# Cut the plain second-layer positions from two to one, with PSUM banks, bias adds, weight sums and stores rearranged to match

A Trainium2 kernel in raw Bass, reviewed for correctness before it was run.

## The reference

~~~python
import numpy as np
import jax
import jax.numpy as jnp
def _softmax(x, axis=-1):
    return jax.nn.softmax(x, axis=axis)
def _gelu(x):
    return jax.nn.gelu(x, approximate=True)
def _silu(x):
    return jax.nn.silu(x)
def _sigmoid(x):
    return jax.nn.sigmoid(x)
def _layernorm(x, axis=-1, eps=1e-05):
    m = jnp.mean(x, axis=axis, keepdims=True)
    v = jnp.var(x, axis=axis, keepdims=True)
    return (x - m) / jnp.sqrt(v + eps)
def _scatter_add(tgt, idx, src, axis=0):
    return tgt.at[idx].add(src)
def _segment_sum(src, seg, n):
    return jax.ops.segment_sum(src, seg, n)
kernel_name = 'mk_flamingo_gated_d1_seqx_r2_5f55a1'
def setup_inputs(seed: int=0):
    np.random.seed(seed)
    _w = jnp.asarray
    def _rec_inputs():
        import jax
        import jax.numpy as jnp
        _rk = jax.random.key(seed)
        x = -0.000125 + 0.9999 * jax.random.normal(jax.random.fold_in(_rk, 1), (8, 512, 512), jnp.float32)
        _lenS = 512 - jax.random.randint(jax.random.fold_in(_rk, 7), (8,), 0, max(1, 512 // 4) + 1, jnp.int32)
        _lenS2 = 512 - jax.random.randint(jax.random.fold_in(_rk, 8), (8,), 0, max(1, 512 // 4) + 1, jnp.int32)
        _ctx_1024P = jax.random.normal(jax.random.fold_in(_rk, 11), (8, 16, 512), jnp.float32)
        _ctx_1024c = jax.random.dirichlet(jax.random.fold_in(_rk, 511), 0.3 * jnp.ones((16,), jnp.float32), (8, 512))
        _ctx_1024t = jnp.einsum('bsk,bkd->bsd', _ctx_1024c, _ctx_1024P)
        _ctx_1024t = _ctx_1024t * jax.lax.rsqrt(jnp.mean(jnp.square(_ctx_1024t)) + 1e-12) * 0.953939
        ctx_1024 = -1.52775e-05 + 0.999936 * (_ctx_1024t + 0.3 * jax.random.normal(jax.random.fold_in(_rk, 611), (8, 512, 512), jnp.float32))
        _g = jax.random.normal(jax.random.fold_in(_rk, 9001), (2, 1), jnp.float32)
        _g = jnp.sign(_g) * jnp.maximum(jnp.abs(_g), 1.0) + (_g == 0) * 1.0
        g_xattn = _g[0]
        g_ffn = _g[1]
        return (x, ctx_1024, g_xattn, g_ffn)
    x, ctx_1024, g_xattn, g_ffn = _rec_inputs()
    def _L0_xattn_setup():
        import jax, jax.numpy as jnp
        import numpy as np
        N_HEADS = 4
        IN_FEATURES = 512
        def _channel_attention(qm, km, vm, scale):
            b, n, c = qm.shape
            d = c // N_HEADS
            qh = qm.reshape(b, n, N_HEADS, d).transpose(0, 2, 3, 1)
            kh = km.reshape(b, n, N_HEADS, d).transpose(0, 2, 3, 1)
            vh = vm.reshape(b, n, N_HEADS, d).transpose(0, 2, 3, 1)
            scores = jnp.einsum('bhdn,bhen->bhde', qh, kh) * scale
            attn = jax.nn.softmax(scores, axis=-1)
            out = jnp.einsum('bhde,bhen->bhdn', attn, vh)
            return out.transpose(0, 3, 1, 2).reshape(b, n, c)
        key = jax.random.key(seed)
        ks = jax.random.split(key, 20)
        B, HW, C = (2, 8192, 512)
        inp = {'q': jax.random.normal(ks[0], (B, HW, C), dtype=jnp.float32), 'k': jax.random.normal(ks[1], (B, HW, C), dtype=jnp.float32), 'v': jax.random.normal(ks[2], (B, HW, C), dtype=jnp.float32)}
        names = ['wqg', 'bqg', 'wkg', 'bkg', 'wvg', 'bvg', 'wql', 'bql', 'wkl', 'bkl', 'wvl', 'bvl', 'wp', 'bp']
        for i, n in enumerate(names):
            inp[n] = jax.random.normal(ks[3 + i], (C,), dtype=jnp.float32)
        return inp
    _L0_xattn_all = _L0_xattn_setup()
    _L0_xattn_in = {k: v for k, v in _L0_xattn_all.items() if k in ('wqg', 'bqg', 'wkg', 'bkg', 'wvg', 'bvg', 'wql', 'bql', 'wkl', 'bkl', 'wvl', 'bvl', 'wp', 'bp')}
    del _L0_xattn_all
    def _L0_ffn_setup():
        import jax, jax.numpy as jnp
        import numpy as np
        QP = 127.0
        MIN_RANGE = 1e-06
        def _ste_round(x):
            return x + jax.lax.stop_gradient(jnp.round(x) - x)
        def _quant_per_tensor(x):
            scale = jnp.maximum(jnp.max(jnp.abs(x)), MIN_RANGE) / QP
            return (_ste_round(x / scale), scale)
        def _qlinear(x2d, w, b):
            xq, sx = _quant_per_tensor(x2d)
            wq, sw = _quant_per_tensor(w)
            out = jnp.matmul(xq, wq.T) + b[None, :]
            return out * (sw * sx)
        key = jax.random.key(seed)
        k = jax.random.split(key, 5)
        B, N, D, H = (8, 512, 512, 2048)
        return {'x': jax.random.normal(k[0], (B, N, D), dtype=jnp.float32), 'w1': jax.random.normal(k[1], (H, D), dtype=jnp.float32) * 0.02, 'b1': jax.random.normal(k[2], (H,), dtype=jnp.float32) * 0.02, 'w2': jax.random.normal(k[3], (D, H), dtype=jnp.float32) * 0.02, 'b2': jax.random.normal(k[4], (D,), dtype=jnp.float32) * 0.02}
    _L0_ffn_all = _L0_ffn_setup()
    _L0_ffn_in = {k: v for k, v in _L0_ffn_all.items() if k in ('w1', 'b1', 'w2', 'b2')}
    del _L0_ffn_all
    return {'x': x, 'ctx_1024': ctx_1024, 'g_xattn': g_xattn, 'g_ffn': g_ffn, 'L0_xattn_wqg': _L0_xattn_in['wqg'], 'L0_xattn_bqg': _L0_xattn_in['bqg'], 'L0_xattn_wkg': _L0_xattn_in['wkg'], 'L0_xattn_bkg': _L0_xattn_in['bkg'], 'L0_xattn_wvg': _L0_xattn_in['wvg'], 'L0_xattn_bvg': _L0_xattn_in['bvg'], 'L0_xattn_wql': _L0_xattn_in['wql'], 'L0_xattn_bql': _L0_xattn_in['bql'], 'L0_xattn_wkl': _L0_xattn_in['wkl'], 'L0_xattn_bkl': _L0_xattn_in['bkl'], 'L0_xattn_wvl': _L0_xattn_in['wvl'], 'L0_xattn_bvl': _L0_xattn_in['bvl'], 'L0_xattn_wp': _L0_xattn_in['wp'], 'L0_xattn_bp': _L0_xattn_in['bp'], 'L0_ffn_w1': _L0_ffn_in['w1'], 'L0_ffn_b1': _L0_ffn_in['b1'], 'L0_ffn_w2': _L0_ffn_in['w2'], 'L0_ffn_b2': _L0_ffn_in['b2']}
def reference(x, ctx_1024, g_xattn, g_ffn, L0_xattn_wqg, L0_xattn_bqg, L0_xattn_wkg, L0_xattn_bkg, L0_xattn_wvg, L0_xattn_bvg, L0_xattn_wql, L0_xattn_bql, L0_xattn_wkl, L0_xattn_bkl, L0_xattn_wvl, L0_xattn_bvl, L0_xattn_wp, L0_xattn_bp, L0_ffn_w1, L0_ffn_b1, L0_ffn_w2, L0_ffn_b2):
    import jax
    import jax.numpy as jnp
    def _L0_xattn_ref(q, k, v, wqg, bqg, wkg, bkg, wvg, bvg, wql, bql, wkl, bkl, wvl, bvl, wp, bp):
        import jax, jax.numpy as jnp
        import numpy as np
        N_HEADS = 4
        IN_FEATURES = 512
        def _channel_attention(qm, km, vm, scale):
            b, n, c = qm.shape
            d = c // N_HEADS
            qh = qm.reshape(b, n, N_HEADS, d).transpose(0, 2, 3, 1)
            kh = km.reshape(b, n, N_HEADS, d).transpose(0, 2, 3, 1)
            vh = vm.reshape(b, n, N_HEADS, d).transpose(0, 2, 3, 1)
            scores = jnp.einsum('bhdn,bhen->bhde', qh, kh) * scale
            attn = jax.nn.softmax(scores, axis=-1)
            out = jnp.einsum('bhde,bhen->bhdn', attn, vh)
            return out.transpose(0, 3, 1, 2).reshape(b, n, c)
        scale = IN_FEATURES ** (-0.5)
        att_global = _channel_attention(q * wqg + bqg, k * wkg + bkg, v * wvg + bvg, scale)
        att_local = _channel_attention(q * wql + bql, k * wkl + bkl, v * wvl + bvl, scale)
        att = att_global + att_local
        return 2.0 * att * wp + bp
    def _L0_ffn_ref(x, w1, b1, w2, b2):
        import jax, jax.numpy as jnp
        import numpy as np
        QP = 127.0
        MIN_RANGE = 1e-06
        def _ste_round(x):
            return x + jax.lax.stop_gradient(jnp.round(x) - x)
        def _quant_per_tensor(x):
            scale = jnp.maximum(jnp.max(jnp.abs(x)), MIN_RANGE) / QP
            return (_ste_round(x / scale), scale)
        def _qlinear(x2d, w, b):
            xq, sx = _quant_per_tensor(x2d)
            wq, sw = _quant_per_tensor(w)
            out = jnp.matmul(xq, wq.T) + b[None, :]
            return out * (sw * sx)
        B, N, D = x.shape
        h = _qlinear(x.reshape(-1, D), w1, b1)
        h = jax.nn.gelu(h, approximate=False)
        o = _qlinear(h, w2, b2)
        return o.reshape(B, N, -1)
    x = x + jnp.tanh(g_xattn[0]) * _L0_xattn_ref(_layernorm(x, axis=-1), ctx_1024, ctx_1024, L0_xattn_wqg, L0_xattn_bqg, L0_xattn_wkg, L0_xattn_bkg, L0_xattn_wvg, L0_xattn_bvg, L0_xattn_wql, L0_xattn_bql, L0_xattn_wkl, L0_xattn_bkl, L0_xattn_wvl, L0_xattn_bvl, L0_xattn_wp, L0_xattn_bp)
    x = x + jnp.tanh(g_ffn[0]) * _L0_ffn_ref(_layernorm(x, axis=-1), L0_ffn_w1, L0_ffn_b1, L0_ffn_w2, L0_ffn_b2)
    return x
_drawn_inputs = setup_inputs
def setup_inputs(seed=0):
    import zlib
    import numpy as np
    out = dict(_drawn_inputs(seed))
    spreads = {}
    factors = {}
    for name, (base, spread) in spreads.items():
        noise = np.random.default_rng([zlib.crc32(name.encode()), seed]).standard_normal(out[name].shape)
        drawn = base * np.exp(spread * noise) if base else spread * noise
        out[name] = jnp.asarray(drawn.astype(out[name].dtype))
    for name, factor in factors.items():
        out[name] = (out[name] * factor).astype(out[name].dtype)
    return out
~~~

## The kernel before

This version passed the check below.

Parts that the change does not touch are left out, as marked.

~~~python
from contextlib import ExitStack
import concourse.bass as bass
from concourse import mybir
P = 128
F32 = mybir.dt.float32
BF16 = mybir.dt.bfloat16
F16 = mybir.dt.float16
I16 = mybir.dt.int16
ALU = mybir.AluOpType
ACT = mybir.ActivationFunctionType
AX = mybir.AxisListType
EPS = 1e-5
QP = 127.0
MIN_RANGE = 1e-6
MAGIC = 12582912.0
def gated_xattn_ffn(nc, x, ctx, ctxT, gates, cols, turned, b2, rows, blocks, w1T, w2T, out):
    B, N, D = x.shape
    HID = w1T.shape[1]
    NH = D // P
    NT = N // P
    KH = HID // P
    T = B * NT
    SCALE = float(D) ** -0.5
    PIECES = 8
    PW = NH * HID // PIECES
    SLOTS = 3
    CH = 4
    CW = KH // CH * N
    SPILLED = B - SLOTS
    MAXIMA = B * CH - 2 + 2 * KH // CH
    PAIR = 2 * P + 1
    PLAIN = 2
    HK = KH // 2
    HN = N // 2
    assert (B, N, D, HID) == (8, 512, 512, 2048)
    x_v = x.rearrange("b (p i) d -> b p i d", i=NT)
    ctx_v = ctx.rearrange("b (p i) d -> b p i d", i=NT)
    out_v = out.rearrange("b (p i) d -> b p i d", i=NT)
    w1_v = w1T.rearrange("(k p) (a n) -> p k a n", p=P, a=PIECES // NH)
    w2_v = w2T.rearrange("(q k p) n -> q p k n", p=P, q=PIECES)
    spill = nc.dram_tensor("spilled_hidden", (SPILLED * CH, P, CW), F32, kind="Internal").ap()
    with ExitStack() as es:
        def sb(name, shape, dt):
            return es.enter_context(nc.sbuf_tensor(name, shape, dt))
        def sem(name):
            return es.enter_context(nc.semaphore(name))
        X = sb("X", [P, B, NT, D], F32)
# ... lines 48 to 83 left out
        RUNS = NT * NH // 2 - 1
# ... lines 85 to 115 left out
        WQ, BQ, WV, BV = \
            [[colv[:, (4 * g + c) * NH:(4 * g + c + 1) * NH] for g in range(2)] for c in range(4)]
        WP = colv[:, 8 * NH:9 * NH]
        B1 = colv[:, 9 * NH:9 * NH + KH]
        PS = es.enter_context(nc.psum_tensor("PS", [P, 8, 512], F32))
# ... lines 121 to 127 left out
        OUT_BANK = [0, 1, 6, 7]
        def spread(bank):
            return PS[:, bank, 0:P]
        H_BANK = [0, 1, 2, 3, 6, 7]
# ... lines 132 to 166 left out
        w1_step, w1y_done, w1q_done = (sem(n) for n in ("w1_step", "w1y_done", "w1q_done"))
        w1_all, w2_all, x_all, h_all = (sem(n) for n in ("w1_all", "w2_all", "x_all", "h_all"))
        w2_step, w2y_done, w2q_done = (sem(n) for n in ("w2_step", "w2y_done", "w2q_done"))
        xs_step, xs_pow, scales = (sem(n) for n in ("xs_step", "xs_pow", "scales"))
        y_done, xq_done, xT_done, xqT_done = (sem(n) for n in ("y_done", "xq_done", "xT_done", "xqT_done"))
        h_done, gelu_done, hm_done = (sem(n) for n in ("h_done", "gelu_done", "hm_done"))
        spilled = [sem(f"spilled{s}") for s in range(SLOTS)]
        back_in = [[sem(f"back_in{s}_{c}") for c in range(CH)] for s in range(SLOTS)]
        hs_step, hscale = sem("hs_step"), sem("hscale")
        b2_done, xb_done, hy_done, hq_done = (sem(n) for n in ("b2_done", "xb_done", "hy_done", "hq_done"))
        hq_used = [sem(f"hq_used{c}") for c in range(CH - 1)]
        product_done = sem("product_done")
        hq_half = sem("hq_half")
        weight_sums, t1_done, multiplied, added = (sem(n) for n in ("weight_sums", "t1_done", "multiplied", "added"))
        a11_done, a12_done, a22_done, s1_done, s2_done, s3_done, s4_done = (sem(n) for n in
            ("a11_done", "a12_done", "a22_done", "s1_done", "s2_done", "s3_done", "s4_done"))
        out_done, stored = sem("out_done"), sem("stored")
        def keys(b, i, a, h):
            return k_sb[b % 2][:, i, a, h * (P + 1):h * (P + 1) + P]
        def key_tile(b, i):
            k = k_sb[b % 2][:, i]
            return bass.AP(tensor=k.tensor, offset=k.offset, ap=[k.ap[0], [PAIR, NH // 2], [P + 1, 2], [1, P]])
        def key_loads(b):
            return 48 * (b // 2) + 48
        def loads(b):
# ... lines 192 to 198 left out
        def positions(eng, body):
            for p in range(B):
                body(p, (p + SPILLED) % B, (p + SPILLED) % SLOTS, p // SLOTS, p % 2)
        def place_of(p):
            return (p + SPILLED) % B, (p + SPILLED) % SLOTS
        def numbers(p, rows, k):
# ... lines 205 to 209 left out
            return operand.rearrange("p (c k) n -> p c k n", c=2)
        def A11(p):
            return own(p, 0)
        def S1(p):
            return own(p, 1)
        def S2(p):
            return own(p, 2)
        def A12(p):
            return own(p, 3)
        def S4(p):
            return blocks_h[:, 0]
        def S3(p):
            return blocks_h[:, 1 + 2 * (p % 2)]
        def A22(p):
            return blocks_h[:, 2]
        LAST_BANK = (3, 4, 6)
        def bank_of(p, n):
            return LAST_BANK[n] if p == B - 1 else 3 * (p % 2) + n
        def sums_of(p, n):
            if (p, n) == (B - 1, 1):
                return PS[:, 4:6, 0:HN]
            return PS[:, bank_of(p, n), :].rearrange("p (j n) -> p j n", j=2)
        def quarter_of(p, rows, cols):
            return X[:, place_of(p)[0], 2 * rows:2 * rows + 2, HN * cols:HN * cols + HN]
        def order(p):
            first = [(p, 1), (p, 5)] + ([(p - 1, 4)] if p > PLAIN else []) + [(p, 6), (p, 2)]
            return first + ([(p, 3), (p, 7)] if p < B - 1 else [(p, 7), (p, 3), (p, 4)])
        TURN = {product: n + 1 for n, product in enumerate(m for p in range(PLAIN, B) for m in order(p))}
        def count(p):
            return p - PLAIN + 1
        block = es.enter_context(nc.Block())
        @block.sync
        def _(sp):
# ... lines 243 to 280 left out
                if b + 2 < B:
                    load_x(b + 2)
                load_cT(b)
                if b == 2:
                    load_w1(3)
            for q in range(PIECES):
                load_w2(q)
            for g in range(SPILLED):
                for c in range(CH):
                    sp.wait_ge(gelu_done, KH * g + (c + 1) * KH // CH + len(H_BANK))
                    sp.dma_start(spill[g * CH + c], ring[:, (g % SLOTS) * CH + c, :]).then_inc(spilled[g % SLOTS], 16)
            for p in range(B):
                g = (p - 1 + SPILLED) % B
                if p > PLAIN:
                    sp.wait_ge(added, TURN[p - 1, 4])
                    sp.dma_start(out_v[g], X[:, g, :, :]).then_inc(stored, 16)
                if p + SLOTS < B:
                    for c in range(CH):
                        if p < PLAIN:
                            sp.wait_ge(hq_done, KH * p + (c + 1) * KH // CH)
                        elif c == 0:
                            sp.wait_ge(s2_done, count(p))
                            sp.wait_ge(s3_done, count(p))
                            sp.wait_ge(multiplied, TURN[p, 1])
                        elif c == 1:
                            sp.wait_ge(multiplied, TURN[p, 5])
                        elif c == 2:
                            sp.wait_ge(a22_done, count(p))
                            sp.wait_ge(s4_done, count(p))
                            sp.wait_ge(multiplied, TURN[p, 6])
                        else:
                            sp.wait_ge(multiplied, TURN[p, 2])
                        if p == 0 and c == 0:
                            for n in range(SLOTS):
                                sp.wait_ge(spilled[n], 16 * CH * len(range(n, SPILLED, SLOTS)) + 1)
                        sp.dma_start(ring[:, place_of(p)[1] * CH + c, :],
                                     spill[place_of(p + SLOTS)[0] * CH + c]).then_inc(back_in[place_of(p)[1]][c], 16)
                if 1 <= p <= PLAIN:
                    sp.wait_ge(out_done, NT * (p + 2))
                    sp.dma_start(out_v[g], X[:, g, :, :]).then_inc(stored, 16)
            g = place_of(B - 1)[0]
            sp.wait_ge(added, TURN[B - 1, 7])
            sp.dma_start(out_v[g, :, 2:4, HN:D], X[:, g, 2:4, HN:D]).then_inc(stored, 16)
            sp.wait_ge(added, TURN[B - 1, 3])
            sp.dma_start(out_v[g, :, 0:2, :], X[:, g, 0:2, :]).then_inc(stored, 16)
            for j in range(2):
                sp.wait_ge(added, TURN[B - 1, 4] + j)
                sp.dma_start(out_v[g, :, 2 + j, 0:HN], X[:, g, 2 + j, 0:HN]).then_inc(stored, 16)
            sp.wait_ge(stored, 16 * (B - 1 + 4))
        @block.gpsimd
        def _(pool):
            for semaphore in [xqT_done, hm_done, product_done] + spilled + hq_used + [a for c in back_in for a in c]:
                pool.sem_inc(semaphore, 1)
            nc.gpsimd.memset(ident[:, :], 0.0).then_inc(zeroed, 1)
# ... lines 335 to 348 left out
            def rstd_x(b):
                pool.wait_ge(aggr_done, 4 * b + 4)
                wait(pool, q_done, 4 * b)
                nc.gpsimd.tensor_scalar(ve1[:, :], mv[:, :, 1], EPS, 1.0, ALU.add, ALU.mult).then_inc(ln_step, 1)
                nc.gpsimd.tensor_scalar(nmean1[:, :], mv[:, :, 0], -1.0, 1.0, ALU.mult, ALU.mult).then_inc(ln_step, 1)
                pool.wait_ge(ln_step, 3 * b + 2)
# ... lines 355 to 357 left out
            def key_sum(b):
                pool.wait_ge(k_in[b % 2], key_loads(b))
                wait(pool, sk_done, b)
                total = ksum.rearrange("p (a h) e -> p a h e", a=2)
                nc.gpsimd.tensor_tensor(total, key_tile(b, 0), key_tile(b, 1), ALU.add).then_inc(ks_step, 1)
                for i in range(2, NT):
                    pool.wait_ge(ks_step, 3 * b + i - 1)
                    nc.gpsimd.tensor_tensor(total, total, key_tile(b, i), ALU.add).then_inc(ks_step, 1)
            def key_rows(b):
                pool.wait_ge(kc_done, b - 1)
# ... lines 368 to 375 left out
            def rstd_out(b):
                if b < B - 1:
                    pool.wait_ge(sq_done, 4 * b + 4)
                    nc.gpsimd.tensor_scalar(ve2[:, 4 * b:4 * b + 4], ssq[:, 4 * b:4 * b + 4], 1.0 / D, EPS,
                                            ALU.mult, ALU.add).then_inc(ve_done, 1)
                if b < B - 1:
                    pool.wait_ge(ve_done, b + 1)
# ... lines 383 to 386 left out
            def quantise_w1(q):
                pool.wait_ge(w1_step, 4 * NH + 4)
                w = w_stage[:, q * PW:q * PW + PW]
                nc.gpsimd.tensor_scalar(w, w, ISW1, MAGIC, ALU.mult, ALU.add).then_inc(w1y_done, 1)
                pool.wait_ge(w1y_done, q + 1)
                nc.gpsimd.tensor_scalar(w1q[:, q * PW:q * PW + PW], w, -MAGIC, 1.0, ALU.add, ALU.mult).then_inc(w1q_done, 1)
            pool.wait_ge(consts, 9)
            for b in range(-2, B + 1):
                if b + 2 < B:
                    rstd_x(b + 2)
                if b == B - 2:
# ... lines 398 to 401 left out
                    for i in range(NT):
                        nc.gpsimd.tensor_scalar(y_first[:, i].rearrange("p k d -> p (k d)"), X[:, 0, i, :],
                                                nmean[:, i:i + 1], rstd[:, i:i + 1], ALU.add, ALU.mult).then_inc(yf_done, 1)
                if 1 <= b < B - 1:
                    key_rows(b + 1)
# ... lines 407 to 427 left out
            for n, q in enumerate(range(CH)):
                w = w_stage[:, q * CW:(q + 1) * CW]
                nc.gpsimd.tensor_scalar(w, w, ISW2, MAGIC, ALU.mult, ALU.add).then_inc(w2y_done, 1)
                pool.wait_ge(w2y_done, n + 1)
                nc.gpsimd.tensor_scalar(w2q[:, q * CW:(q + 1) * CW], w, -MAGIC, 1.0,
                                        ALU.add, ALU.mult).then_inc(w2q_done, 1)
            pool.wait_ge(w2q_done, CH)
            pool.wait_ge(h_done, KH * (B - 2))
            nc.gpsimd.tensor_tensor(T3, B22, B12, ALU.subtract).then_inc(weight_sums, 1)
            pool.wait_ge(weight_sums, 1)
            pool.wait_ge(h_done, KH * (B - 1))
            nc.gpsimd.tensor_tensor(T2, T3, B11, ALU.add).then_inc(weight_sums, 1)
        @block.scalar
        def _(act):
# ... lines 442 to 448 left out
            def squares(b, tiles):
# ... lines 450 to 452 left out
                if b < B - 2:
                    act.wait_ge(x2_done, 4 * b + 4)
                    nc.scalar.activation(nmean[:, 4 * b:4 * b + 4], sums[:, 4 * b:4 * b + 4], ACT.Copy,
                                         scale=-1.0 / D).then_inc(nm_done, 4)
                for i in tiles:
                    t = 4 * b + i
                    if b >= B - 2:
                        act.wait_ge(x2_done, t + 1)
                        nc.scalar.activation(nmean[:, t:t + 1], sums[:, t:t + 1], ACT.Copy,
                                             scale=-1.0 / D).then_inc(nm_done, 1)
                    act.wait_ge(nm_done, t + 1)
                    nc.scalar.activation(out[:, i, :], X[:, b, i, :], ACT.Square, bias=nmean[:, t:t + 1],
# ... lines 465 to 471 left out
            def key_copy(b):
                act.wait_ge(sk_done, b + 1)
                act.wait_ge(r_done, b)
                nc.scalar.activation(Rh[0:64, :], psK, ACT.Identity, scale=1.0, bias=acol[0:64, 64:65]).then_inc(kc_done, 1)
            def left_rows(b):
                act.wait_ge(aT_done, b + 1)
                wait(act, r_done, b)
                nc.scalar.activation(L_sb[0:64, :], psA, ACT.Copy).then_inc(L_done, 1)
            def local_out(b):
                wait(act, o_done, 4 * (b - 1))
                for h in range(NH):
                    nc.scalar.activation(M_sb[b % 2][:, h, :], psT[:, NH + h, :], ACT.Copy,
                                         scale=WV[1][:, h:h + 1]).then_inc(tl_done, 1)
            def normalise(b):
                act.wait_ge(nmr_done, b + 1)
                wait(act, g_done, b - 1)
                for i in range(NT if b > 1 else 2):
                    nc.scalar.activation(q_sb[b % 2][:, i].rearrange("p h d -> p (h d)"), X[:, b, i, :], ACT.Identity,
                                         scale=rstd1[:, i:i + 1], bias=nmr1[:, i:i + 1]).then_inc(q_done, 1)
            def exponentials(b):
                wait(act, t_done, b)
# ... lines 493 to 497 left out
            def quantise_last_w1():
                act.wait_ge(w1_step, 4 * NH + 4)
                w = w_stage[:, (PIECES - 1) * PW:PIECES * PW]
                nc.scalar.activation(w, w, ACT.Copy, scale=ISW1, bias=MAGIC).then_inc(w1a_step, 1)
                act.wait_ge(w1a_step, 1)
                nc.scalar.activation(w1q[:, (PIECES - 1) * PW:PIECES * PW], w, ACT.Copy, scale=1.0,
# ... lines 504 to 507 left out
            for g in range(2):
                for h in range(NH):
                    nc.scalar.activation(W2o[:, NH * g + h, :], PS[:, 2 + g, h * P:(h + 1) * P], ACT.Copy,
                                         scale=WQ[g][:, h:h + 1]).then_inc(scaled, 1)
            left_rows(0)
            normalise(1)
            exponentials(0)
            for g in range(2):
                nc.scalar.activation(bvb[:, NH * g:NH * g + NH, :],
                                     BV[g].rearrange("p (h r) -> p h r", r=1).to_broadcast([P, NH, P]),
                                     ACT.Copy).then_inc(scaled, 1)
            nc.scalar.activation(bpt, psC, ACT.Copy, scale=tg[:, 0:1]).then_inc(scaled, 1)
            for b in range(B):
                weights_out(b)
# ... lines 522 to 542 left out
            for k in (1, 3):
                nc.scalar.activation(ring16[:, 3, k * N:(k + 1) * N], PS[:, 2 + k, :], ACT.Copy,
                                     scale=ISX).then_inc(ya_done, 1)
            act.wait_ge(scales, 1)
            def group(g, s, turn, last):
                act.wait_ge(spilled[s], 16 * CH * turn + 1)
                for h in range(KH):
                    c = h // (KH // CH)
                    if h == 0:
                        act.wait_ge(hm_done, turn * (CH * SLOTS) + 1)
                    if g == 1 and h == KH // 2:
                        act.wait_ge(xT_done, 3)
                    if g == 2 and h % (KH // CH) == 0:
                        act.wait_ge(w2q_done, c + 1)
                    act.wait_ge(h_done, KH * g + h + 1)
                    nc.scalar.activation(ring[:, s * CH + c, (h % CH) * N:(h % CH + 1) * N], PS[:, hidden_bank(s, h), :], ACT.Gelu,
                                         scale=SC1, bias=bias1[:, h:h + 1]).then_inc(gelu_done, 1)
            groups(act, group)
            act.wait_ge(h_done, KH * B)
            act.dma_start(b2t, b2.to_broadcast([P, D])).then_inc(b2_in, 16)
            act.wait_ge(hscale, 1)
            for k in range(2 * KH // CH):
                c, n = k // (KH // CH), k % (KH // CH)
                a = N // 2 if k == 0 else 0
                nc.scalar.activation(hq16[:, c, n, a:N], ring[:, (SPILLED % SLOTS) * CH + c, n * N + a:(n + 1) * N],
                                     ACT.Copy, scale=ISH).then_inc(hy_done, 1)
            def chunk(s, turn, c):
                act.wait_ge(back_in[s][c], 16 * turn + 1)
                nc.scalar.activation(ring16[:, s * CH + c, 0:CW], ring[:, s * CH + c, :], ACT.Copy,
                                     scale=ISH).then_inc(hy_done, KH // CH)
            def rows_of(p):
                for c in range(2 if p == 0 else 0, CH):
                    chunk(place_of(p)[1], p // SLOTS, c)
            def plain_a12(p):
                act.wait_ge(hy_done, KH * p + KH)
                nc.scalar.activation(split(A12(p)), numbers(p, 0, 1), ACT.Copy).then_inc(a12_done, 1)
            def plain_a22(p):
                if p == PLAIN:
                    act.wait_ge(hq_used[2], PLAIN + 1)
                else:
                    act.wait_ge(multiplied, TURN[p - 1, 4])
                nc.scalar.activation(split(A22(p)), numbers(p, 1, 1), ACT.Copy).then_inc(a22_done, 1)
            for p in range(PLAIN + 1):
                rows_of(p)
            plain_a12(PLAIN)
# ... lines 588 to 593 left out
        def _(dve):
            V = nc.vector
            dve.sem_inc(out_done, 2 * NT)
            def normalise(b):
                dve.wait_ge(nmr_done, b + 1)
                for i in (2, 3):
                    V.tensor_scalar(q_sb[b % 2][:, i].rearrange("p h d -> p (h d)"), X[:, b, i, :], rstd1[:, i:i + 1],
                                    nmr1[:, i:i + 1], ALU.mult, ALU.add).then_inc(q_done, 1)
            def tile_statistics(b, tiles):
                for i in tiles:
                    if i == 0:
                        dve.wait_ge(first_in if b == 0 else x_in[b], 16)
                        wait(dve, aggr_done, 4 * b)
                    if b == 0 and i == 2:
# ... lines 608 to 674 left out
            def weighted(b):
# ... lines 676 to 678 left out
                for j in range(2 * NH):
                    V.tensor_scalar(E_sb[:, j, :], E_sb[:, j, :], rw[:, j:j + 1], None, ALU.mult).then_inc(en_done, 1)
            def half_weighted(g):
                heads = slice(NH * g, NH * g + NH)
                dve.wait_ge(exp_done, NH * g + NH)
                V.reciprocal(rZ[:, heads], Z[:, heads]).then_inc(first_rz if g == 0 else rz_done, 1)
                dve.wait_ge(first_rz if g == 0 else rz_done, 1)
                V.tensor_tensor(rw[:, heads], rZ[:, heads], wp2[:, heads], ALU.mult).then_inc(first_rw if g == 0 else rw_done, 1)
                dve.wait_ge(first_rw if g == 0 else rw_done, 1)
                for j in range(NH * g, NH * g + NH):
                    V.tensor_scalar(E_sb[:, j, :], E_sb[:, j, :], rw[:, j:j + 1], None, ALU.mult).then_inc(en_done, 1)
            def constant_row(b):
                dve.wait_ge(scaled, 2 * NH + 3)
                dve.wait_ge(c_done, b + 1)
                wait(dve, o_done, 4 * b)
                V.tensor_tensor(c_sb, psC, bpt, ALU.add).then_inc(row_done, 1)
            def value_weights(b):
                dve.wait_ge(tn_done, 2 * b + 1)
                for h in range(NH):
                    dve.wait_ge(tl_done, NH * b + h + 1)
                    V.scalar_tensor_tensor(M_sb[b % 2][:, h, :], psT[:, h, :], WV[0][:, h:h + 1], M_sb[b % 2][:, h, :],
                                           ALU.mult, ALU.add).then_inc(m_done, 1)
            def add_product(b, tiles):
                for i in tiles:
# ... lines 703 to 776 left out
            dve.wait_ge(sq_done, T)
            V.tensor_scalar(ve2[:, T - 4:T], ssq[:, T - 4:T], 1.0 / D, EPS, ALU.mult, ALU.add).then_inc(last_ve, 1)
            largest_of_tiles(B - 1, range(NT - 1, NT))
            dve.wait_ge(last_ve, 1)
# ... lines 781 to 793 left out
            def x_scale():
# ... lines 795 to 797 left out
                dve.wait_ge(xs_step, 7)
                V.tensor_scalar(bias1[:, :], B1, SC1, None, ALU.mult).then_inc(scales, 1)
            def quantise_first():
                yt = ring16[:, 3, 0:NH * N].rearrange("p (k n) -> p k n", k=NH)
                def shifted(k):
                    V.tensor_scalar(yt[:, k], PS[:, 2 + k, :], ISX, None, ALU.mult).then_inc(y_done, 2)
                def integers(k):
                    if k % 2 == 0:
# ... lines 806 to 814 left out
                for k in range(1, NH):
                    integers(k)
            def quantise_x(g, s, turn):
                if isinstance(g, int) and g == 2:
                    s = 1
                    dve.wait_ge(xT_done, 2)
                    dve.wait_ge(xq_done, 4)
                else:
                    dve.wait_ge(spilled[s], 16 * CH * turn + 1)
                if isinstance(g, int) and g >= SLOTS:
                    dve.wait_ge(hm_done, CH * (g - SLOTS + 1) + 1)
                dve.wait_ge(xs_step, 8)
                yt = ring16[:, s * CH + 3, 0:NT * D].rearrange("p (i d) -> p i d", i=NT)
                xq = ring[:, s * CH + 2, 0:CW // 2].bitcast(BF16)
                for i in range(NT):
                    V.tensor_scalar(yt[:, i, :], X[:, g, i, :],
                                    nmean[:, bass.ds(4 * g + i, 1)], rstd[:, bass.ds(4 * g + i, 1)],
                                    ALU.add, ALU.mult).then_inc(y_done, 1)
                dve.wait_ge(y_done, 4 * g + 4)
                V.tensor_copy(xq, yt.rearrange("p i d -> p (i d)")).then_inc(xq_done, 4)
# ... lines 835 to 851 left out
            x_scale()
            V.tensor_scalar(rstd[:, :], rstd[:, :], ISX, None, ALU.mult).then_inc(xs_step, 1)
            quantise_x(1, 1, 0)
            for k in range(CH - 1):
# ... lines 856 to 866 left out
            V.reciprocal(ISW2, SW2).then_inc(w2_step, 1)
            def group(g, s, turn, last):
                if g > 1 and not last:
                    quantise_x(g + 1, (s + 1) % SLOTS, turn + (s + 1) // SLOTS)
# ... lines 871 to 876 left out
                group_max(g, s, 2)
                group_max(g, s, 3)
            groups(dve, group)
            dve.wait_ge(hm_done, MAXIMA + 1)
            V.tensor_reduce(HMAX, hmax[:, :], AX.X, ALU.max).then_inc(hs_step, 1)
            dve.wait_ge(h_all, 1)
            V.tensor_reduce(HALL, spread(5), AX.X, ALU.max).then_inc(hs_step, 1)
            dve.wait_ge(hs_step, 2)
            V.tensor_scalar(SH, HALL, MIN_RANGE, 1.0 / QP, ALU.max, ALU.mult).then_inc(hs_step, 1)
            dve.wait_ge(hs_step, 3)
            V.reciprocal(ISH, SH).then_inc(hscale, 1)
            def finish(p, g, par):
                dve.wait_ge(xb_done, 2 * p + 2)
                for i in range(NT):
                    dve.wait_ge(product_done, NT * p + i + 2)
                    xi = X[:, g, i, :]
                    V.scalar_tensor_tensor(xi, PS[:, par * NT + i, :], SC2, xi, ALU.mult, ALU.add).then_inc(out_done, 1)
            def chunk(p, s, c):
                dve.wait_ge(hy_done, KH * p + (c + 1) * KH // CH)
                if c < CH - 1:
                    dve.wait_ge(hq_used[c], p + 1)
                else:
                    dve.wait_ge(product_done, NT * p + 1)
                V.tensor_copy(hq[:, c].rearrange("p k n -> p (k n)"), ring16[:, s * CH + c, 0:CW]).then_inc(hq_done, KH // CH)
            dve.wait_ge(hscale, 1)
            V.tensor_scalar(hq16[:, 0, 0, 0:N // 2], ring[:, (SPILLED % SLOTS) * CH, 0:N // 2], ISH, None,
                            ALU.mult).then_inc(hq_half, 1)
            dve.wait_ge(hq_half, 1)
            V.tensor_copy(hq[:, 0, 0, 0:N // 2], hq16[:, 0, 0, 0:N // 2]).then_inc(hq_half, 1)
            V.scalar_tensor_tensor(SC2, SH, SW2, tg[:, 1:2], ALU.mult, ALU.mult).then_inc(hs_step, 1)
            for k in range(2 * KH // CH):
                c, n = k // (KH // CH), k % (KH // CH)
                a = N // 2 if k == 0 else 0
                dve.wait_ge(hy_done, k + 1)
                V.tensor_copy(hq[:, c, n, a:N], hq16[:, c, n, a:N]).then_inc(hq_done, 1)
            for c in range(2, CH - 1):
                chunk(0, SPILLED % SLOTS, c)
            dve.wait_ge(hs_step, 4)
            dve.wait_ge(b2_in, 16)
            V.tensor_scalar(b2t, b2t, SC2, None, ALU.mult).then_inc(b2_done, 1)
            def plain_a11(p):
                dve.wait_ge(hy_done, KH * p + KH // 2)
                V.tensor_copy(split(A11(p)), numbers(p, 0, 0)).then_inc(a11_done, 1)
            def first_sum(p):
                dve.wait_ge(hy_done, KH * p + KH)
                V.tensor_tensor(split(S1(p)), numbers(p, 1, 0), numbers(p, 1, 1), ALU.add).then_inc(s1_done, 1)
            def second_sum(p):
                dve.wait_ge(s1_done, count(p))
                V.tensor_tensor(split(S2(p)), split(S1(p)), numbers(p, 0, 0), ALU.subtract).then_inc(s2_done, 1)
            def third_sum(p):
                if p == PLAIN:
                    dve.wait_ge(hq_used[1], PLAIN + 1)
                elif p == PLAIN + 1:
                    dve.wait_ge(product_done, NT * PLAIN + 1)
                else:
                    dve.wait_ge(multiplied, TURN[p - 2, 7])
                V.tensor_tensor(split(S3(p)), numbers(p, 0, 0), numbers(p, 1, 0), ALU.subtract).then_inc(s3_done, 1)
            def fourth_sum(p):
                dve.wait_ge(s2_done, count(p))
                if p == PLAIN:
                    dve.wait_ge(hq_used[0], PLAIN + 1)
                else:
                    dve.wait_ge(multiplied, TURN[p - 1, 3])
                V.tensor_tensor(split(S4(p)), numbers(p, 0, 1), split(S2(p)), ALU.subtract).then_inc(s4_done, 1)
            def add_bias(p, half):
                xg = X[:, place_of(p)[0], 2 * half:2 * half + 2, :]
                V.tensor_tensor(xg, xg, b2t.rearrange("p (i d) -> p i d", i=1).to_broadcast([P, 2, D]),
                                ALU.add).then_inc(xb_done, 1)
            def add_quarter(p, product, bank, rows, cols):
                dve.wait_ge(multiplied, TURN[p, product])
                x = quarter_of(p, rows, cols)
                V.scalar_tensor_tensor(x, sums_of(p, bank), SC2, x, ALU.mult, ALU.add).then_inc(added, 1)
            def plain(p, g, s, par):
                n = p + 1
                chunk(p, s, CH - 1)
                add_bias(p, 0)
                add_bias(p, 1)
                if n < PLAIN:
                    for c in range(CH - 1):
                        chunk(n, (s + 1) % SLOTS, c)
                else:
                    plain_a11(n)
                    dve.wait_ge(weight_sums, 2)
                    V.tensor_tensor(T4, B21, T2, ALU.subtract).then_inc(weight_sums, 1)
                    dve.wait_ge(hq_used[1], PLAIN + 1)
                    V.tensor_tensor(T1, B12, B11, ALU.subtract).then_inc(t1_done, 1)
                    first_sum(n)
                    second_sum(n)
                    add_bias(n, 0)
                    add_bias(n, 1)
                finish(p, g, par)
            def position(p, g, s, turn, par):
                n = p + 1
                if p < PLAIN:
                    plain(p, g, s, par)
                    return
                fourth_sum(p)
                dve.wait_ge(xb_done, 2 * p + 2)
                add_quarter(p, 1, 1, 0, 0)
                third_sum(p)
                add_quarter(p, 5, 2, 1, 1)
                if n < B:
                    add_bias(n, 0)
                if p > PLAIN:
                    add_quarter(p - 1, 4, 1, 1, 0)
                if n < B:
                    plain_a11(n)
                add_quarter(p, 6, 1, 0, 1)
                if n < B:
                    first_sum(n)
                dve.wait_ge(added, TURN[p, 1])
                add_quarter(p, 2, 0, 0, 0)
                if n < B:
                    second_sum(n)
                    dve.wait_ge(added, TURN[p, 6])
                    add_quarter(p, 3, 2, 0, 1)
                    add_bias(n, 1)
                dve.wait_ge(added, TURN[p, 5])
                add_quarter(p, 7, 1, 1, 1)
                if n == B:
                    dve.wait_ge(added, TURN[p, 6])
                    add_quarter(p, 3, 2, 0, 1)
                    for j in range(2):
                        dve.wait_ge(multiplied, TURN[p, 4] + j)
                        x = X[:, g, 2 + j, 0:HN]
                        V.scalar_tensor_tensor(x, sums_of(p, 1)[:, j], SC2, x, ALU.mult, ALU.add).then_inc(added, 1)
            dve.wait_ge(b2_done, 1)
            positions(dve, position)
        @block.tensor
        def _(pe):
            def keep_warm(n, bank=2):
                for _ in range(n):
                    nc.tensor.matmul(PS[:, bank, 0:P], ident[:, :], ident[:, :], start=True, stop=True)
            def across(bank, column):
                return nc.tensor.transpose(spread(bank), column.to_broadcast([P, P]), ident[:, :])
            def gram(b):
                pe.wait_ge(k_in[b % 2], key_loads(b))
                pe.wait_ge(q_done, 4 * b + 4)
# ... lines 1015 to 1141 left out
            pe.wait_ge(w1v_done, 1)
            def group(g, s, turn, last):
                for h in range(KH):
                    if g == 1 and h == 1:
# ... lines 1146 to 1173 left out
            def plain(p, par):
                pe.wait_ge(out_done, NT * (p + 1))
                for c in range(CH):
                    pairs = [(k, i) for k in range(KH // CH) for i in range(NT)]
                    if c == CH - 1:
                        pairs = [(k, i) for i in range(NT) for k in range(KH // CH)]
                    for k, i in pairs:
                        kk = c * (KH // CH) + k
                        if p == 0 and kk == 0 and i == 0:
                            pe.wait_ge(hq_half, 2)
                        elif p == 0 and kk == 0 and i == NT // 2:
                            pe.wait_ge(hq_done, 1)
                        elif i == 0:
                            pe.wait_ge(hq_done, KH * p + kk + 1)
                        mm = nc.tensor.matmul(PS[:, par * NT + i, :], hq[:, c, k, i * P:(i + 1) * P], w2v[:, kk, :],
                                              start=(kk == 0), stop=(kk == KH - 1))
                        if kk == KH - 1:
                            mm.then_inc(product_done, 1)
                    if c < CH - 1:
                        mm.then_inc(hq_used[c], 1)
            def product(p, bank, left, right, start):
                for j in range(2):
# ... lines 1196 to 1199 left out
                    if (p, j) == (B - 1, 0) and right is T4:
                        mm.then_inc(multiplied, 1)
                mm.then_inc(multiplied, 1)
            def product_4(p):
                pe.wait_ge(weight_sums, 3)
                pe.wait_ge(a22_done, count(p))
                pe.wait_ge(added, TURN[p, 7])
                product(p, 1, A22(p), T4, False)
            def product_3(p):
                pe.wait_ge(s4_done, count(p))
                pe.wait_ge(added, TURN[p, 5])
                product(p, 2, S4(p), B22, False)
            def product_7(p):
                pe.wait_ge(s3_done, count(p))
                pe.wait_ge(added, TURN[p, 6])
                product(p, 1, S3(p), T3, False)
            def position(p, g, s, turn, par):
                if p < PLAIN:
                    plain(p, par)
                    return
                if p < PLAIN + 2:
                    pe.wait_ge(out_done, NT * (p + 1))
                else:
                    pe.wait_ge(added, TURN[p - 2, 4])
                pe.wait_ge(a11_done, count(p))
                product(p, 1, A11(p), B11, True)
# ... lines 1226 to 1243 left out
_OUT = ((8, 512, 512), "float32")
def kernel(**inputs):
# ... lines 1246 to 1250 left out
    B, N, D = v["x"].shape
    NH = D // P
# ... lines 1253 to 1287 left out
    args = [nc.dram_tensor(n, a.shape, mb.dt.from_np(a.dtype), kind="ExternalInput").ap() for n, a in arrays.items()]
    args.append(nc.dram_tensor("out_0", _OUT[0], mb.dt.from_np(np.dtype(_OUT[1])), kind="ExternalOutput").ap())
# ... lines 1290 to 1293 left out
~~~

## The change

The second FFN layer runs its first positions as ordinary matmuls and the rest as a seven-product Winograd scheme. This version makes only position 0 plain, so position 1 also saves a product. Odd positions before the last move to banks 4 to 6, clear of position 0's four banks. The bias additions move behind the products, one position late, and the vector engine converts the third block of position 0 itself, so that the tensor engine waits less.

~~~diff
--- before.py
+++ after.py
@@ -28,9 +28,9 @@
     CW = KH // CH * N
     SPILLED = B - SLOTS
     MAXIMA = B * CH - 2 + 2 * KH // CH
     PAIR = 2 * P + 1
-    PLAIN = 2
+    PLAIN = 1
     HK = KH // 2
     HN = N // 2
     assert (B, N, D, HID) == (8, 512, 512, 2048)
     x_v = x.rearrange("b (p i) d -> b p i d", i=NT)
@@ -175,9 +175,9 @@
         hs_step, hscale = sem("hs_step"), sem("hscale")
         b2_done, xb_done, hy_done, hq_done = (sem(n) for n in ("b2_done", "xb_done", "hy_done", "hq_done"))
         hq_used = [sem(f"hq_used{c}") for c in range(CH - 1)]
         product_done = sem("product_done")
-        hq_half = sem("hq_half")
+        hq_half, third_block = sem("hq_half"), sem("third_block")
         weight_sums, t1_done, multiplied, added = (sem(n) for n in ("weight_sums", "t1_done", "multiplied", "added"))
         a11_done, a12_done, a22_done, s1_done, s2_done, s3_done, s4_done = (sem(n) for n in
             ("a11_done", "a12_done", "a22_done", "s1_done", "s2_done", "s3_done", "s4_done"))
         out_done, stored = sem("out_done"), sem("stored")
@@ -218,14 +218,14 @@
             return own(p, 3)
         def S4(p):
             return blocks_h[:, 0]
         def S3(p):
-            return blocks_h[:, 1 + 2 * (p % 2)]
+            return blocks_h[:, 1 + 2 * ((p - PLAIN) % 2)]
         def A22(p):
             return blocks_h[:, 2]
         LAST_BANK = (3, 4, 6)
         def bank_of(p, n):
-            return LAST_BANK[n] if p == B - 1 else 3 * (p % 2) + n
+            return LAST_BANK[n] if p == B - 1 else 4 * (p % 2) + n
         def sums_of(p, n):
             if (p, n) == (B - 1, 1):
                 return PS[:, 4:6, 0:HN]
             return PS[:, bank_of(p, n), :].rearrange("p (j n) -> p j n", j=2)
@@ -289,12 +289,8 @@
                 for c in range(CH):
                     sp.wait_ge(gelu_done, KH * g + (c + 1) * KH // CH + len(H_BANK))
                     sp.dma_start(spill[g * CH + c], ring[:, (g % SLOTS) * CH + c, :]).then_inc(spilled[g % SLOTS], 16)
             for p in range(B):
-                g = (p - 1 + SPILLED) % B
-                if p > PLAIN:
-                    sp.wait_ge(added, TURN[p - 1, 4])
-                    sp.dma_start(out_v[g], X[:, g, :, :]).then_inc(stored, 16)
                 if p + SLOTS < B:
                     for c in range(CH):
                         if p < PLAIN:
                             sp.wait_ge(hq_done, KH * p + (c + 1) * KH // CH)
@@ -314,12 +310,18 @@
                             for n in range(SLOTS):
                                 sp.wait_ge(spilled[n], 16 * CH * len(range(n, SPILLED, SLOTS)) + 1)
                         sp.dma_start(ring[:, place_of(p)[1] * CH + c, :],
                                      spill[place_of(p + SLOTS)[0] * CH + c]).then_inc(back_in[place_of(p)[1]][c], 16)
-                if 1 <= p <= PLAIN:
-                    sp.wait_ge(out_done, NT * (p + 2))
+                if p >= 1:
+                    g = place_of(p - 1)[0]
+                    if p <= PLAIN:
+                        sp.wait_ge(out_done, NT * (p + 2))
+                    else:
+                        sp.wait_ge(added, TURN[p - 1, 4])
+                    sp.wait_ge(xb_done, 2 * p)
                     sp.dma_start(out_v[g], X[:, g, :, :]).then_inc(stored, 16)
             g = place_of(B - 1)[0]
+            sp.wait_ge(xb_done, 2 * B)
             sp.wait_ge(added, TURN[B - 1, 7])
             sp.dma_start(out_v[g, :, 2:4, HN:D], X[:, g, 2:4, HN:D]).then_inc(stored, 16)
             sp.wait_ge(added, TURN[B - 1, 3])
             sp.dma_start(out_v[g, :, 0:2, :], X[:, g, 0:2, :]).then_inc(stored, 16)
@@ -565,15 +567,15 @@
                 c, n = k // (KH // CH), k % (KH // CH)
                 a = N // 2 if k == 0 else 0
                 nc.scalar.activation(hq16[:, c, n, a:N], ring[:, (SPILLED % SLOTS) * CH + c, n * N + a:(n + 1) * N],
                                      ACT.Copy, scale=ISH).then_inc(hy_done, 1)
-            def chunk(s, turn, c):
+            def chunk(s, turn, c, n):
                 act.wait_ge(back_in[s][c], 16 * turn + 1)
                 nc.scalar.activation(ring16[:, s * CH + c, 0:CW], ring[:, s * CH + c, :], ACT.Copy,
-                                     scale=ISH).then_inc(hy_done, KH // CH)
+                                     scale=ISH).then_inc(hy_done, n)
             def rows_of(p):
-                for c in range(2 if p == 0 else 0, CH):
-                    chunk(place_of(p)[1], p // SLOTS, c)
+                for c in range(CH - 1 if p == 0 else 0, CH):
+                    chunk(place_of(p)[1], p // SLOTS, c, KH // 2 if p == 0 else KH // CH)
             def plain_a12(p):
                 act.wait_ge(hy_done, KH * p + KH)
                 nc.scalar.activation(split(A12(p)), numbers(p, 0, 1), ACT.Copy).then_inc(a12_done, 1)
             def plain_a22(p):
@@ -885,10 +887,11 @@
             V.tensor_scalar(SH, HALL, MIN_RANGE, 1.0 / QP, ALU.max, ALU.mult).then_inc(hs_step, 1)
             dve.wait_ge(hs_step, 3)
             V.reciprocal(ISH, SH).then_inc(hscale, 1)
             def finish(p, g, par):
-                dve.wait_ge(xb_done, 2 * p + 2)
                 for i in range(NT):
+                    if i == NT - 1:
+                        first_sum(p + 1)
                     dve.wait_ge(product_done, NT * p + i + 2)
                     xi = X[:, g, i, :]
                     V.scalar_tensor_tensor(xi, PS[:, par * NT + i, :], SC2, xi, ALU.mult, ALU.add).then_inc(out_done, 1)
             def chunk(p, s, c):
@@ -908,10 +911,13 @@
                 c, n = k // (KH // CH), k % (KH // CH)
                 a = N // 2 if k == 0 else 0
                 dve.wait_ge(hy_done, k + 1)
                 V.tensor_copy(hq[:, c, n, a:N], hq16[:, c, n, a:N]).then_inc(hq_done, 1)
-            for c in range(2, CH - 1):
-                chunk(0, SPILLED % SLOTS, c)
+                if k == 3:
+                    V.tensor_scalar(hq16[:, 2].rearrange("p k n -> p (k n)"), ring[:, (SPILLED % SLOTS) * CH + 2, :], ISH, None,
+                                    ALU.mult).then_inc(third_block, 1)
+            dve.wait_ge(third_block, 1)
+            V.tensor_copy(hq[:, 2], hq16[:, 2]).then_inc(hq_done, KH // CH)
             dve.wait_ge(hs_step, 4)
             dve.wait_ge(b2_in, 16)
             V.tensor_scalar(b2t, b2t, SC2, None, ALU.mult).then_inc(b2_done, 1)
             def plain_a11(p):
@@ -946,61 +952,66 @@
                 dve.wait_ge(multiplied, TURN[p, product])
                 x = quarter_of(p, rows, cols)
                 V.scalar_tensor_tensor(x, sums_of(p, bank), SC2, x, ALU.mult, ALU.add).then_inc(added, 1)
             def plain(p, g, s, par):
-                n = p + 1
                 chunk(p, s, CH - 1)
-                add_bias(p, 0)
-                add_bias(p, 1)
-                if n < PLAIN:
-                    for c in range(CH - 1):
-                        chunk(n, (s + 1) % SLOTS, c)
-                else:
-                    plain_a11(n)
-                    dve.wait_ge(weight_sums, 2)
-                    V.tensor_tensor(T4, B21, T2, ALU.subtract).then_inc(weight_sums, 1)
-                    dve.wait_ge(hq_used[1], PLAIN + 1)
-                    V.tensor_tensor(T1, B12, B11, ALU.subtract).then_inc(t1_done, 1)
-                    first_sum(n)
-                    second_sum(n)
-                    add_bias(n, 0)
-                    add_bias(n, 1)
+                dve.wait_ge(hq_used[1], PLAIN + 1)
+                V.tensor_tensor(T1, B12, B11, ALU.subtract).then_inc(t1_done, 1)
+                dve.wait_ge(weight_sums, 2)
+                V.tensor_tensor(T4, B21, T2, ALU.subtract).then_inc(weight_sums, 1)
+                plain_a11(p + 1)
                 finish(p, g, par)
+                second_sum(p + 1)
             def position(p, g, s, turn, par):
                 n = p + 1
                 if p < PLAIN:
                     plain(p, g, s, par)
                     return
-                fourth_sum(p)
-                dve.wait_ge(xb_done, 2 * p + 2)
-                add_quarter(p, 1, 1, 0, 0)
+                if p == PLAIN:
+                    add_quarter(p, 1, 1, 0, 0)
+                    fourth_sum(p)
+                else:
+                    fourth_sum(p)
+                    add_quarter(p, 1, 1, 0, 0)
                 third_sum(p)
                 add_quarter(p, 5, 2, 1, 1)
-                if n < B:
-                    add_bias(n, 0)
                 if p > PLAIN:
                     add_quarter(p - 1, 4, 1, 1, 0)
                 if n < B:
                     plain_a11(n)
+                if p == PLAIN:
+                    dve.wait_ge(out_done, NT * (p + 2))
+                else:
+                    dve.wait_ge(added, TURN[p - 1, 4])
+                add_bias(p - 1, 0)
                 add_quarter(p, 6, 1, 0, 1)
                 if n < B:
                     first_sum(n)
+                else:
+                    add_bias(p - 1, 1)
                 dve.wait_ge(added, TURN[p, 1])
                 add_quarter(p, 2, 0, 0, 0)
                 if n < B:
                     second_sum(n)
                     dve.wait_ge(added, TURN[p, 6])
                     add_quarter(p, 3, 2, 0, 1)
-                    add_bias(n, 1)
+                    add_bias(p - 1, 1)
+                    dve.wait_ge(added, TURN[p, 5])
+                    add_quarter(p, 7, 1, 1, 1)
+                    return
+                dve.wait_ge(added, TURN[p, 2])
+                add_bias(p, 0)
                 dve.wait_ge(added, TURN[p, 5])
                 add_quarter(p, 7, 1, 1, 1)
-                if n == B:
-                    dve.wait_ge(added, TURN[p, 6])
-                    add_quarter(p, 3, 2, 0, 1)
-                    for j in range(2):
-                        dve.wait_ge(multiplied, TURN[p, 4] + j)
-                        x = X[:, g, 2 + j, 0:HN]
-                        V.scalar_tensor_tensor(x, sums_of(p, 1)[:, j], SC2, x, ALU.mult, ALU.add).then_inc(added, 1)
+                dve.wait_ge(added, TURN[p, 7])
+                add_bias(p, 1)
+                dve.wait_ge(xb_done, 2 * B - 1)
+                add_quarter(p, 3, 2, 0, 1)
+                dve.wait_ge(xb_done, 2 * B)
+                for j in range(2):
+                    dve.wait_ge(multiplied, TURN[p, 4] + j)
+                    x = X[:, g, 2 + j, 0:HN]
+                    V.scalar_tensor_tensor(x, sums_of(p, 1)[:, j], SC2, x, ALU.mult, ALU.add).then_inc(added, 1)
             dve.wait_ge(b2_done, 1)
             positions(dve, position)
         @block.tensor
         def _(pe):
~~~

## The check

The check is the build for the chip, then a run in the instruction-level simulator with its race detector on. The run must end, and the outputs must be finite and agree with the reference within bounds. The ways it can end:

A. it passes
B. a data race: two accesses to the same memory (SBUF, PSUM or DRAM) that nothing orders, a PSUM bank conflict among them
C. a semaphore race: a wait that different increments can meet, or an increment or clear that is not ordered with a wait and can change what the wait sees
D. deadlock or hang: instructions wait on each other for ever, whether the build finds the cycle, the simulator stops, or the run times out
E. NaN or inf turns up in an output or on the way
F. wrong values: finite, but they differ from the reference by more than the check allows
G. a read of memory that was never written or still holds another tile's data, or an access out of bounds
H. the build refuses the kernel: no space, an operand or instruction that the hardware rules do not allow, or a check of the builder such as low-precision accumulation
I. the chip stops the program with an error

## The review, before the run

**Counts with PLAIN = 1.**
- `out_done` starts at 8 and `finish(0)` brings it to 12. PE at p=1 needs 8, PE at p=2 needs 12, and SP and `add_bias(0, ·)` need 12. All are met.
- `hq_used[c]` is 1 from the pool plus 1 from PE, which gives the 2 = PLAIN+1 that `third_sum`, `fourth_sum`, `plain_a22` and T1 wait for.
- `product_done` ends at 1+4 = 5, which `third_sum(2)` needs.
- `hy_done` for position 0 is 8 single steps plus one step of `KH // 2` = 8, so 16. Position 1 ends at 32.
- `hq_done` is 8, then 12 from the third block, then 16 from `chunk(p, s, CH - 1)`. SP's refill waits of 4, 8, 12 and 16 match.
- `xb_done` is 2 per position for p=1..6, which gives 12. Position 7 takes it to 13 and 14 for position 6, then 15 and 16 for itself. The waits `2 * p`, `2 * B - 1` and `2 * B` agree.
- `stored` gets 7+4 = 11 transfers, as waited for.
- DVE adds in the order 1, 5, (p-1,4), 6, 2, 3, 7, and at the last position 7, 3, 4. This is `order(p)`, so `added` and `TURN` agree.

**PSUM.** Position 0 holds banks 0–3 and position 1 holds 4–6, so `finish(0)` and product 1 of position 1 do not meet. Position 2 takes 0–2 after `out_done` 12. The last position takes 3, 4+5 and 6, while position 6 still holds bank 1. Banks 4–6 of position 5 are released by `added, TURN[p - 2, 4]`. Safe.

**X.** `add_bias(p - 1, ·)` follows `out_done` or `added, TURN[p - 1, 4]`. At the last position each add that follows a bias on the same rows waits on `xb_done`. The stores wait on both semaphores. Safe.

**Third block.** DVE writes `hq16[:, 2]`, waits on `third_block`, then copies. This needs `hq16` to have a third block. Its declaration is not shown, but an int16 view of the whole of `hq` is the natural reading.

**Deadlock.** `finish(0)` waits inside `first_sum(1)` for `hy_done` 32, which ACT reaches without refills. Position 1 now takes product 1 before `fourth_sum`, and that product needs only `a11_done`. No cycle found.

**Weight sums: the place to trust least.** The pool computes `T3 = B22 - B12` and `T2 = T3 + B11`, and announces them only through `weight_sums`. DVE computes `T1 = B12 - B11`.

The location of T1 is not shown, but the guard `dve.wait_ge(hq_used[1], PLAIN + 1)` points to it. That count means PE has finished k rows 0–7 of `w2v` in every plain position, and those rows are exactly B11 and B12. No product uses B12 afterwards, and the `hq` blocks are already given to S4, S3 and A22. Building T2 from T3 rather than from T1 also fits a T1 that overwrites B12 late. T1 is therefore very probably written over B12.

The old code waited for `weight_sums` 2 before T4 and then wrote T1, so the pool's read of B12 was ordered before the overwrite. The new code writes T1 first and waits for `weight_sums` 2 afterwards. The wait on `hq_used[1]` carries PE's history, and nothing in the shown `plain` or hidden-layer code gives PE knowledge of `weight_sums`. The pool signals nothing else after T3.

In time, T3 probably runs long before, since it starts at `h_done` 96. Nothing orders it, though: the engines are independent streams joined only by semaphores, as the Trainium skill's architecture page says. A happens-before race detector would report the pool's read of B12 against DVE's write. Values would most likely still be right.

The readers of T2 and T3 remain ordered, because `plain_a11` and `second_sum` follow the `weight_sums` wait.

**Numerics.** One more position uses the already accepted fp16 sums, and the bias is added later in fp32. Minor.

Chances: A 0.31, B 0.55, C 0.03, D 0.03, E 0.01, F 0.02, G 0.02, H 0.03, I 0.00.

Forecast: B

## The result

The version failed with a data race.

~~~text
RaceCondition: Single-core race (core 0)
WRITE(w2q) without proper synchronization with prior op READ(w2q) which is Pool instruction #178, but this WRITE is only synchronized with Pool instructions through #177.
Prior Instruction I-587 :  PL TensorTensor wait:S[h_done]>=96 out=[dt.float16@mid_set+4096:[[6144, 128], [1, 2048]]] in=[dt.float16@w2q_set+4352:[[8192, 128], [512, 8], [1, 256]], dt.float16@w2q_set+256:[[8192, 128], [512, 8], [1, 256]]] op=AluOpType.subtract  update:S[weight_sums]++1
Current Instruction I-2198 : DVE TensorTensor wait:S[hq_used1]>=2 out=[dt.float16@w2q_set+256:[[8192, 128], [512, 8], [1, 256]]] in=[dt.float16@w2q_set+256:[[8192, 128], [512, 8], [1, 256]], dt.float16@w2q_set:[[8192, 128], [512, 8], [1, 256]]] op=AluOpType.subtract  update:S[t1_done]++1
~~~

## The repair

A later version passed the same check. Against the failing version:

~~~diff
--- before.py
+++ after.py
@@ -948,22 +948,22 @@
                 xg = X[:, place_of(p)[0], 2 * half:2 * half + 2, :]
                 V.tensor_tensor(xg, xg, b2t.rearrange("p (i d) -> p i d", i=1).to_broadcast([P, 2, D]),
                                 ALU.add).then_inc(xb_done, 1)
             def add_quarter(p, product, bank, rows, cols):
                 dve.wait_ge(multiplied, TURN[p, product])
                 x = quarter_of(p, rows, cols)
                 V.scalar_tensor_tensor(x, sums_of(p, bank), SC2, x, ALU.mult, ALU.add).then_inc(added, 1)
             def plain(p, g, s, par):
                 chunk(p, s, CH - 1)
+                dve.wait_ge(weight_sums, 2)
+                V.tensor_tensor(T4, B21, T2, ALU.subtract).then_inc(weight_sums, 1)
                 dve.wait_ge(hq_used[1], PLAIN + 1)
                 V.tensor_tensor(T1, B12, B11, ALU.subtract).then_inc(t1_done, 1)
-                dve.wait_ge(weight_sums, 2)
-                V.tensor_tensor(T4, B21, T2, ALU.subtract).then_inc(weight_sums, 1)
                 plain_a11(p + 1)
                 finish(p, g, par)
                 second_sum(p + 1)
             def position(p, g, s, turn, par):
                 n = p + 1
                 if p < PLAIN:
                     plain(p, g, s, par)
                     return
                 if p == PLAIN:
~~~

## Why

**What collides.** The pool computes `nc.gpsimd.tensor_tensor(T3, B22, B12, ALU.subtract)`. The message prints its second input as `w2q_set+256:[[8192, 128], [512, 8], [1, 256]]`. That is k rows 0 to 7 of the second-layer weights on each partition, columns 256 to 511, which is B12.

DVE computes `V.tensor_tensor(T1, B12, B11, ALU.subtract)`. The message prints its output at the same offset with the same pattern. T1 is therefore written in place over B12, and all 2048 elements per partition overlap. If T1 went first, the pool would read `B12 - B11` where it means to read B12.

**What orders the two.** In the failing `plain`, DVE runs in this order:
1. `dve.wait_ge(hq_used[1], PLAIN + 1)`
2. T1
3. `dve.wait_ge(weight_sums, 2)`
4. T4

With `PLAIN = 1` the first wait asks for 2. One count is the pool's opening `pool.sem_inc(semaphore, 1)`. The other is PE's `mm.then_inc(hq_used[c], 1)` after `c = 1` of position 0. By then PE has read k rows 0 to 7 of the weights, so the wait protects B12 from PE.

It does not protect B12 from the pool. The pool's own count there comes long before T3, and the shown code gives PE no wait on `weight_sums` before that matmul. T3 and T2 are announced only by `then_inc(weight_sums, 1)`, which raise it to 1 and then 2. The one DVE wait that sees them stood after the write.

The tool states this exactly. T3 is Pool instruction #178, and the write is ordered after Pool instructions only through #177. Which instruction is #177 is not shown. The printed `S[h_done]>=96` on T3 is `KH * (B - 2)` = 16 × 6.

T2 is not part of the report. It reads T3 and B11, and T1 does not write B11.

**How the change brought it in.** The old `plain` also had both waits, but `dve.wait_ge(weight_sums, 2)` and T4 stood before T1. That wait therefore served at least two instructions: T4, which needs T2, and T1, which must not overwrite B12 before T3 has read it. Rewriting `plain` swapped the pairs and kept the first service but lost the second.

**The repair.** It moves `dve.wait_ge(weight_sums, 2)` and the T4 line above the `hq_used[1]` wait. Value 2 needs the completions of both T3 and T2, so T3's read of B12 has ended before DVE starts T1. This is a real ordering through a semaphore, so it cures the race.

The moved wait is the line that does it. T4 moves with it because it needs the same wait, but its position is not what removes the race. A `dve.wait_ge(weight_sums, 1)` before T1 should also have been enough, since T3 brings the first count (not run).

The repair touches nothing else. The new banks, the late bias adds, the third-block conversion, the `hy_done` step of 8 and the moved stores are all in the version that passed, so none of them is to blame.

**What stays open.** The result shows the race report alone. In this run T3's READ was the prior access, so it came before T1's write; whether T3 would read altered bytes on a chip is not shown.

## On a chip

The missing order is real on a chip: the Trainium skill's architecture page says that the engines run in parallel and synchronise only through semaphores, so a late T3 would read `B12 - B11` and spoil T3, the T2 and T4 built from it, and the products that use them. By the code T3 may start at `h_done` 96, while T1 follows position 0's first matmuls, after all 128 hidden blocks, so the bytes would usually be right. No chip run is shown.

## The review in hindsight

The review forecast B and named the right pair of instructions. The deciding step was to ask what else the old `weight_sums` wait protected once T1 had moved in front of it: "the pool's read of B12 was ordered before the overwrite. The new code writes T1 first and waits for `weight_sums` 2 afterwards."

The location of T1 was inferred, not read. The `hq_used[1]` guard covers exactly k rows 0 to 7 of the weights, and no product uses B12 afterwards. The message confirms the inference: output and first input both at `w2q_set+256`.

The review also checked that the remaining wait could not stand in, since `hq_used[1]` carries PE's history and PE had learned nothing of `weight_sums`. The tool's "only synchronized with Pool instructions through #177" agrees.

The other areas it passed, banks, counts and the third block among them, are unchanged in the repaired version, which passes. No real flaw is visible.

## What to carry to other kernels

When two instructions and their waits are swapped, list for each wait every later instruction that relied on it, not only the one directly below it. A wait that looks like an input guard may also keep a later in-place write away from another engine's read. For each write over an operand, name every engine that reads the old bytes and find for each what orders the write after that read, such as a waited semaphore count that is raised on the read's completion, or later by an engine that has waited for that read: here `hq_used[1]` carried only the pool's opening count and PE's, and said nothing about the pool's T3. An engine that has probably finished long ago is still unordered until a wait says so.
